# A change to a kernel

A Trainium2 kernel in raw Bass. Each change is traced through the code before it is run; then its result is given, and at the end why.

## The inputs

From the reference program:

~~~python
kernel_name = 'mk_perceiver_d2_seqx_r8_8bb12e'
~~~

The reference program's inputs, by name, type and shape:

~~~text
x: float32 [2, 128, 256]
ctx_512: float32 [2, 2048, 64]
L0_xattn_Wq: float32 [256, 256]
L0_xattn_Wkv_expand: float32 [512, 64]
L0_xattn_Wout: float32 [256, 256]
L0_attn_W_qkvz: float32 [12288, 256]
L0_attn_W_ba: float32 [64, 256]
L0_attn_conv_w: float32 [8192, 4]
L0_attn_dt_bias: float32 [32]
L0_attn_A_log: float32 [32]
L0_attn_norm_w: float32 [128]
L0_attn_W_out: float32 [256, 4096]
L0_ffn_w1: float32 [1024, 256]
L0_ffn_w2: float32 [256, 1024]
L1_xattn_Wq: float32 [2048, 256]
L1_xattn_w_kc_q: float32 [16, 128, 192]
L1_xattn_w_kc_kv: float32 [16, 128, 64]
L1_xattn_W_qr: float32 [16, 192, 64]
L1_xattn_W_kr: float32 [16, 64, 64]
L1_xattn_Wo: float32 [256, 2048]
L1_attn_W_kv_down: float32 [256, 64]
L1_attn_W_k_nope: float32 [64, 512]
L1_attn_W_k_rope: float32 [64, 256]
L1_attn_W_v: float32 [64, 512]
L1_attn_W_q_down: float32 [256, 192]
L1_attn_W_q_nope: float32 [192, 2048]
L1_attn_W_q_rope: float32 [192, 1024]
L1_attn_W_o: float32 [2048, 256]
L1_ffn_Wg: float32 [8, 256]
L1_ffn_W1: float32 [896, 256]
L1_ffn_W2: float32 [256, 896]
L1_ffn_W3: float32 [896, 256]
L1_ffn_A1: float32 [8, 32, 256]
L1_ffn_B1: float32 [8, 896, 32]
L1_ffn_A2: float32 [8, 32, 896]
L1_ffn_B2: float32 [8, 256, 32]
L1_ffn_A3: float32 [8, 32, 256]
L1_ffn_B3: float32 [8, 896, 32]
~~~

## The kernel

This version passes the check below. Parts that the changes do not touch are left out, as marked.

~~~python
from contextlib import ExitStack
import concourse.bass as bass
from concourse import mybir
F32 = mybir.dt.float32
BF16 = mybir.dt.bfloat16
U32 = mybir.dt.uint32
ALU = mybir.AluOpType
ACT = mybir.ActivationFunctionType
AX = mybir.AxisListType.X
P = 128
B = 2
D = 256
# ... lines 13 to 27 left out
KT = CTX // P
# ... lines 29 to 32 left out
C_ID = 0
# ... lines 34 to 46 left out
        self.eng, self.sem, self.n, self.at, self.per = eng, sem, 0, None, 0
# ... lines 48 to 52 left out
        self.at, self.per, self.start = i, per, self.n
# ... lines 54 to 58 left out
        self.n, self.at = self.start + self.per * turns, None
def build(nc, a, upto=6):
# ... lines 61 to 65 left out
    with ctx:
        bk = [ctx.enter_context(nc.psum_tensor(f"bank{i}", [P, 512], F32))[:] for i in range(4)]
        scores = ctx.enter_context(nc.psum_tensor("scores", [P, 4, 512], F32))
        bk += [scores[:, i, :] for i in range(4)]
        X = sb("X", [P, B, D])
# ... lines 71 to 79 left out
        ident = cst[:, C_ID:C_ID + P]
# ... lines 81 to 91 left out
        def turned(n):
# ... lines 93 to 107 left out
        def ln_tensor(n):
            nc.tensor.wait_ge(s["ln_xn"], B * (n + 1))
            for c in range(DC):
                for b in range(B):
                    last = nc.tensor.transpose(bk[7][:, c * TOK + b * P:c * TOK + (b + 1) * P],
                                               xn[:, b, c * P:(c + 1) * P], ident)
            last.then_inc(s["ln_tr"], 1)
        def ln_scalar(n):
            nc.scalar.wait_ge(s["ln_tr"], turned(n))
            nc.scalar.copy(xnT[:].rearrange("p c t -> p (c t)"), bk[7]).then_inc(s["ln_xT"], 1)
        env.update(ln_vector=ln_vector, ln_gpsimd=ln_gpsimd, ln_tensor=ln_tensor, ln_scalar=ln_scalar, turned=turned)
# ... lines 119 to 126 left out
        def prefetch(sp, stage):
# ... lines 128 to 131 left out
            elif stage == "b":
                env["w_c"]["load"](sp)
                env["w_d"]["load"](sp)
            elif stage in "de":
# ... lines 136 to 168 left out
def stage_a(nc, a, env, own):
    X, xnT, bk, ident, cst, s = (env[k] for k in ("X", "xnT", "bk", "ident", "cst", "s"))
# ... lines 171 to 186 left out
    S = sb("S", [P, B, 4, 4, P])
    nmax = sb("nmax", [P, B, 4, 4])
    sums = sb("sums", [P, B, 4, 4])
# ... lines 190 to 194 left out
    sc_mm, sc_masked, nmax_done, exp_done, tr_mm, tr_cp = (sem(n) for n in "sc_mm sc_masked nmax_done exp_done tr_mm tr_cp".split())
    rec_done, pv_mm, o_cp, ot_mm, ot_cp, y_mm = (sem(n) for n in "rec_done pv_mm o_cp ot_mm ot_cp y_mm".split())
    with nc.Block() as block:
# ... lines 198 to 214 left out
        def _(pe):
# ... lines 216 to 227 left out
            pe.wait_ge(s["ln_xT"], env["turned"](0))
# ... lines 229 to 237 left out
            for b in range(B):
                for j in range(4):
                    rows = slice(32 * j, 32 * j + 32)
# ... lines 241 to 244 left out
            for b in range(B):
                for j in range(4):
                    n = 4 * b + j
                    pe.wait_ge(exp_done, n + 1)
                    for m in range(HG):
                        last = pe.transpose(bk[n][:, m * P:(m + 1) * P], S[:, b, j, m, :], ident)
                    last.then_inc(tr_mm, 1)
# ... lines 252 to 259 left out
            for c in range(DC):
                for b in range(B):
                    last = pe.transpose(bk[1][:, c * TOK + b * P:c * TOK + (b + 1) * P], o[:, b, c * P:(c + 1) * P], ident)
# ... lines 263 to 268 left out
            last.then_inc(y_mm, 1)
        @block.scalar
        def _(act):
            env["ln_scalar"](0)
            for n in range(4):
                act.wait_ge(kq_mm, n + 1)
                dst = (kT if n < 2 else qT)[:, 2 * (n % 2):2 * (n % 2) + 2, :].rearrange("p m t -> p (m t)")
                act.copy(dst, bk[1 + n]).then_inc(kq_cp, 1)
# ... lines 277 to 284 left out
            act.copy(oT[:].rearrange("p c t -> p (c t)"), bk[1]).then_inc(ot_cp, 1)
        @block.vector
        def _(dve):
# ... lines 288 to 299 left out
            for b in range(B):
                for j in range(4):
                    n = 4 * b + j
                    dve.wait_ge(tr_mm, n + 1)
# ... lines 304 to 311 left out
            dve.wait_ge(y_mm, 1)
# ... lines 313 to 330 left out
    return w
def stage_b(nc, a, env, own):
    X, xnT, bk, ident, cst, s, mhalf = (env[k] for k in ("X", "xnT", "bk", "ident", "cst", "s", "mhalf"))
    vlink, plink, alink = env["dve_link"], env["pool_link"], env["act_link"]
    INV = G_HD ** -0.5
    EPS = 1e-6
    HB = 2 * G_V
    LOW = 4
# ... lines 339 to 345 stand in the diff
    PROBLEMS = NB * 2 * U
    def sb(name, shape, dt=F32):
        return own.enter_context(nc.sbuf_tensor("b_" + name, shape, dt))
    def two(name, shape):
        return [sb(f"{name}{x}", shape) for x in range(2)]
    def sem(name):
        env["used"].append(own.enter_context(nc.semaphore("b_" + name)))
        return env["used"][-1]
# ... lines 354 to 356 left out
    DT = sb("DT", [P, G_QK, U * P])
    beta = sb("beta", [P, G_QK, B, RATIO])
    gl = sb("gl", [P, G_QK, B, RATIO])
    ncs, csT = sb("ncs", [P, G_QK * U]), sb("csT", [G_QK * U, P])
    t1, t2, t3 = sb("t1", [P, B, G_V]), sb("t2", [P, B, G_V]), sb("t3", [P, B, G_V])
    cpad = two("cpad", [P, 4, B, TAPS - 1 + P])
    yc, qkv = two("yc", [P, 4, B, P]), two("qkv", [P, 4, B, P])
    ssq = sb("ssq", [P, 2, 2, B])
    Np, T, Vh = two("Np", [P, 2, U, P]), two("T", [P, 2, U, HALF]), two("Vh", [P, 2, U, P])
# ... lines 366 to 372 stand in the diff
    rqs, rq2 = [sb(f"rqs{k}", [P, 2, B]) for k in range(4)], [sb(f"rq2{k}", [P, 2, B]) for k in range(4)]
    nb = two("nb", [P, 2, B, RATIO])
    so, hv, hr, hsc = two("so", [P, U]), two("hv", [P, U]), two("hr", [P, U]), two("hsc", [P, U])
    cs_rows = nc.dram_tensor("b_cs", [1, G_QK * U * P], F32).ap()
    blocks = nc.dram_tensor("b_blocks", [NB, 2 * U, W, W], F32).ap()
    solved = nc.dram_tensor("b_solved", [NB, 2 * U, W, W], F32).ap()
    (ba_mm, ba_act, ba_dve, gl_done, cs_mm, cs_cp, cs_out, dt_masked, dt_done, proj_mm, pads_set, pads_cp, conv_step,
     silu_done, sq_done, kk_mm, vt_mm, z_mm, qk_mm, sz_done, vh_done, norm_var, norm_pow, norm_done, np_done, at_done,
     blk_out, blk_in, sol_done, sol_out, t_zero, t_in, t_upd, tt_last, y_mm, y_cp, tr_mm, tt_cp, zz_mm, zt_mm, tv_mm, vn_done,
     o_mm, so_done, h_var, h_pow, h_done, ht_mm, ht_cp, yp_mm, x_acc) = (sem(n) for n in (
        "ba_mm ba_act ba_dve gl_done cs_mm cs_cp cs_out dt_masked dt_done proj_mm pads_set pads_cp conv_step "
        "silu_done sq_done kk_mm vt_mm z_mm qk_mm sz_done vh_done norm_var norm_pow norm_done np_done at_done "
        "blk_out blk_in sol_done sol_out t_zero t_in t_upd tt_last y_mm y_cp tr_mm tt_cp zz_mm zt_mm tv_mm vn_done "
        "o_mm so_done h_var h_pow h_done ht_mm ht_cp yp_mm x_acc").split())
    CS_PARTS = (range(0, 1), range(1, 2), range(2, 5), range(5, PAIRS))
    cs_in = [sem(f"cs_in{k}") for k in range(len(CS_PARTS))]
    PJ, PZ, PY, YZ, ZT = [bk[0], bk[1]], bk[2], bk[3], [bk[4], bk[6]], [bk[5], bk[7]]
    KK = [PZ, PY]
    TURNS = range(-2, PAIRS)
    def quad(ap):
        return ap.rearrange("p (u k) -> p u k", u=U)
    def decay(j, x):
        return DT[:, 2 * j + x, :]
    def half(ap):
        return ap[:, 0:U * HALF].rearrange("p (u k) -> p u k", u=U)
    def mask(k):
        m = cst[:, C_LV + k * HALF:C_LV + (k + 1) * HALF].bitcast(U32)
        return m.unsqueeze(1).to_broadcast([P, U, HALF])
    def has(i):
        return 0 <= i < PAIRS
    with nc.Block() as block:
        @block.sync
        def _(sp):
            def rows_out():
                sp.wait_ge(cs_cp, 2)
                sp.dma_start(cs_rows[0].rearrange("(u f) -> u f", f=P), csT[:]).then_inc(cs_out, 16)
                sp.wait_ge(cs_out, 16)
                for k, part in enumerate(CS_PARTS):
                    first, n = 2 * U * P * part[0], 2 * U * P * len(part)
                    sp.dma_start(DT[:, 2 * part[0]:2 * part[0] + 2 * len(part), :].rearrange("p g n -> p (g n)"),
                                 cs_rows[:, first:first + n].to_broadcast([P, n])).then_inc(cs_in[k], 16)
            def blocks_out(j):
                sp.wait_ge(np_done, 2 * j + 2)
                for k in range(NB):
                    at = slice(k * W, (k + 1) * W)
                    sp.dma_start(blocks[k].rearrange("u m c -> m u c"), Np[j % 2][at, :, :, at].rearrange("p x u c -> p (x u) c")).then_inc(blk_out, 16)
                sp.wait_ge(blk_out, 16 * NB * (j + 1))
                sp.dma_start(G[:].rearrange("p m c -> p (m c)"), blocks.rearrange("k u m c -> (k u) (m c)")).then_inc(blk_in, 16)
            def blocks_back(j):
# ... lines 422 to 425 left out
                for k in range(NB):
                    at = slice(k * W, (k + 1) * W)
                    to = slice(k * W % HALF, k * W % HALF + W)
                    sp.dma_start(T[j % 2][at, :, :, to].rearrange("p x u c -> p (x u) c"), solved[k].rearrange("u c n -> c u n")).then_inc(t_in, 16)
# ... lines 430 to 459 left out
        def _(pool):
            for x in range(2):
                pool.memset(cpad[x][:], 0.0).then_inc(pads_set, 1)
                pool.memset(TT[x][:], 0.0).then_inc(pads_set, 1)
# ... lines 464 to 466 left out
            def hide(j):
# ... lines 468 to 470 left out
                t = DT[:, 2 * j:2 * j + 2, :].rearrange("p g (u k) -> p (g u) k", u=U)
                for n in range(0, 2 * U, 2):
# ... lines 473 to 478 left out
            def power(i):
                for x in range(2):
                    pool.wait_ge(h_var, 2 * i + x + 1)
                    pool.tensor_tensor(hr[x][:], hv[x][:], mhalf[:, 0:U], ALU.pow).then_inc(h_pow, 1)
            def clear(j):
                if j >= 2:
                    pool.wait_ge(y_mm, 2 * LEV * (j - 1))
                    pool.wait_ge(tr_mm, 2 * LEV * (j - 1))
                pool.memset(T[j % 2][:], 0.0).then_inc(t_zero, 1)
# ... lines 488 to 525 left out
        def _(pe):
            env["ln_tensor"](1)
            pe.wait_ge(w_in, 16)
            pe.wait_ge(s["ln_xT"], env["turned"](1))
# ... lines 530 to 534 left out
            def sums():
                flat = gl[:].rearrange("p g b r -> p (g b r)")
                pe.wait_ge(gl_done, 2)
                pe.matmul(bk[5][:, 0:G_QK * U], cst[:, C_UP:C_UP + P], flat, start=True, stop=True)
                pe.matmul(bk[6][0:G_QK * U, 0:P], flat, cst[:, C_UP:C_UP + P], start=True, stop=True).then_inc(cs_mm, 1)
# ... lines 540 to 553 left out
            def squares(j, x):
                pe.wait_ge(pads_cp, 2 * j + 2)
                pe.wait_ge(silu_done, 2 * j + x + 1)
                for q in range(2):
                    for b in range(B):
                        n = 2 * q + b
                        last = pe.transpose(PJ[x][:, n * P:(n + 1) * P], qkv[x][:, q, b, :], ident)
                last.then_inc(qk_mm, 1)
            def key_products(j, x):
# ... lines 563 to 565 left out
                elif j >= 2:
                    pe.wait_ge(sz_done, 2 * j - 2)
                elif j == 1:
# ... lines 569 to 586 left out
            def values(j, x):
                if x:
                    pe.wait_ge(vh_done, 2 * j + 1)
                elif j:
# ... lines 591 to 593 left out
                for b in range(B):
                    for r in range(RATIO):
                        u = b * RATIO + r
                        last = pe.transpose(PZ[:, u * P:(u + 1) * P], qkv[x][:, 2 + r, b, :], ident)
                last.then_inc(vt_mm, 1)
            def turn_h(i, x):
                pe.wait_ge(h_done, 2 * i + x + 1)
                for u in range(U):
                    last = pe.transpose(ZT[x][:, u * P:(u + 1) * P], hs[x][:, u, :], ident)
                last.then_inc(ht_mm, 1)
            def y_out(i):
# ... lines 605 to 607 left out
                if i:
                    pe.wait_ge(x_acc, i)
                for x in range(2):
                    pe.wait_ge(wo_in[x], 16 * i + 16)
                for b in range(B):
                    for x in range(2):
                        for r in range(RATIO):
# ... lines 615 to 663 stand in the diff
                pe.wait_ge(vh_done, 2 * i + x + 1)
                for u in range(U):
                    last = pe.matmul(YZ[x][:, u * P:(u + 1) * P], TT[x][:, u, :], Vh[i % 2][:, x, u, :], start=True, stop=True)
                last.then_inc(tv_mm, 1)
            def attend(i, x):
                pe.wait_ge(vn_done, 2 * i + x + 1)
                pe.wait_ge(at_done, 2 * i + x + 1)
                for u in range(U):
                    last = pe.matmul(ZT[x][:, u * P:(u + 1) * P], decay(i, x)[:, u * P:(u + 1) * P], vn[x][:, u, :], start=True, stop=True)
                last.then_inc(o_mm, 1)
            for i in TURNS:
                j = i + 2
                front, value, solving, behind = has(j), has(i + 1), has(i), has(i - 1)
                if front:
                    project(j, 0)
                if i == -2:
# ... lines 680 to 687 stand in the diff
                    turn_h(i - 1, 0)
                    turn_h(i - 1, 1)
                if solving:
                    level_turn(i, 0, 0)
                    level_turn(i, 0, 1)
# ... lines 693 to 726 stand in the diff
                    key_products(j, 0)
                if solving:
                    attend(i, 0)
                    attend(i, 1)
            turn_h(PAIRS - 1, 0)
            turn_h(PAIRS - 1, 1)
            y_out(PAIRS - 1)
        @block.scalar
        def _(act):
# ... lines 736 to 744 left out
            def sums():
                act.wait_ge(cs_mm, 1)
                act.copy(csT[:], bk[6][0:G_QK * U, 0:P]).then_inc(cs_cp, 1)
                act.activation(ncs[:], bk[5][:, 0:G_QK * U], ACT.Copy, scale=-1.0).then_inc(cs_cp, 1)
            def decays(j):
# ... lines 750 to 752 left out
                for x in range(2):
                    for u in range(U):
                        t = decay(j, x)[:, u * P:(u + 1) * P]
                        n = (2 * j + x) * U + u
                        last = act.activation(t, t, ACT.Exp, bias=ncs[:, n:n + 1])
                last.then_inc(dt_done, 1)
            def pads(j, x):
                act.wait_ge(proj_mm, 2 * j + x + 1)
                for k in range(2):
                    last = act.copy(cpad[x][:, 2 * k:2 * k + 2, :, TAPS - 1:].rearrange("p c b t -> p (c b) t"),
# ... lines 763 to 787 left out
            def turn_h(i, x):
                act.wait_ge(ht_mm, 2 * i + x + 1)
                act.activation(hT[x][:], quad(ZT[x]), ACT.Copy, scale=normw[:, 0:1]).then_inc(ht_cp, 1)
            def outputs(i, x):
                act.wait_ge(o_mm, 2 * i + x + 1)
                for u in range(U):
                    last = act.activation(yc[x][:, 2 + u // 2, u % 2, :], quad(ZT[x])[:, u, :], ACT.Square, accum_out=so[x][:, u:u + 1])
                last.then_inc(so_done, 1)
            def level_y(i, k, x):
                act.wait_ge(y_mm, 2 * LEV * i + 2 * k + x + 1)
                if k < LEV - 1:
                    act.copy(Ys[x][:], half(YZ[x])).then_inc(y_cp, 1)
                else:
# ... lines 801 to 811 stand in the diff
                front, value, solving, behind = has(j), has(i + 1), has(i), has(i - 1)
                for x in range(2):
                    if behind:
                        outputs(i - 1, x)
                if front:
                    pads(j, 0)
                if i == -2:
                    sums()
                if solving:
                    gates(i, 0)
                    level_y(i, 0, 0)
                    level_y(i, 0, 1)
# ... lines 824 to 840 left out
                if solving:
                    for x in range(2):
                        level_y(i, 1, x)
# ... lines 844 to 846 left out
                if solving:
                    for x in range(2):
                        level_turn(i, 2, x)
                        level_y(i, 2, x)
# ... lines 851 to 867 left out
        def _(dve):
# ... lines 869 to 910 left out
            def keys(j):
                dve.wait_ge(dt_done, j + 1)
                if j >= 2:
                    dve.wait_ge(y_mm, 2 * LEV * (j - 1))
                for n, x in enumerate((1, 0)):
                    dve.wait_ge(kk_mm, 2 * j + n + 1)
                    for b in range(B):
                        for r in range(RATIO):
                            u = b * RATIO + r
                            last = dve.scalar_tensor_tensor(Np[j % 2][:, x, u, :], KK[x][:, (2 * b + 1) * P:(2 * b + 2) * P], nb[j % 2][:, x, b, r:r + 1],
# ... lines 921 to 924 left out
                    dve.wait_ge(np_done, 2 * j + 2)
                    t = quad(decay(j, x))
                    for b in range(B):
                        pair = t[:, b * RATIO:(b + 1) * RATIO, :]
                        last = dve.tensor_tensor(pair, KK[x][:, 2 * b * P:(2 * b + 1) * P].unsqueeze(1).to_broadcast([P, RATIO, P]),
                                                 pair, ALU.mult)
                    last.then_inc(at_done, 1)
# ... lines 932 to 941 stand in the diff
            def weight(i, x):
                dve.wait_ge(tv_mm, 2 * i + x + 1)
                dve.tensor_tensor(vn[x][:], quad(YZ[x]), nb[i % 2][:, x].rearrange("p b r -> p (b r)").unsqueeze(2).to_broadcast([P, U, P]),
                                  ALU.mult).then_inc(vn_done, 1)
            def variance(i, x):
                dve.wait_ge(so_done, 2 * i + x + 1)
                vlink(dve.tensor_tensor(hv[x][:].rearrange("p (b r) -> p b r", b=B), so[x][:].rearrange("p (b r) -> p b r", b=B),
                                        rq2[i % 4][:, x, :].unsqueeze(2).to_broadcast([P, B, RATIO]), ALU.mult))
                dve.tensor_scalar(hv[x][:], hv[x][:], EPS, None, ALU.add).then_inc(h_var, 1)
            def heads(i, x):
# ... lines 952 to 954 left out
                for u in range(U):
                    last = dve.scalar_tensor_tensor(hs[x][:, u, :], quad(ZT[x])[:, u, :], hsc[x][:, u:u + 1], sz[i % 2][x][:, u, :],
                                                    ALU.mult, ALU.mult)
                last.then_inc(h_done, 1)
            for i in TURNS:
# ... lines 960 to 971 left out
                if solving:
                    update(i, 0, 0)
                    update(i, 0, 1)
# ... lines 975 to 978 left out
                if solving:
                    update(i, 1, 0)
                    update(i, 1, 1)
# ... lines 982 to 1003 left out
def stage_c(nc, a, env, own):
# ... lines 1005 to 1022 left out
    xq_done, tr_mm, tr_cp, h_mm, h_done, f_done, y_mm, idb = (sem(n) for n in "xq_done tr_mm tr_cp h_mm h_done f_done y_mm idb".split())
    TOT = [bk[1][:, 0:1], bk[7][:, 0:1]]
    with nc.Block() as block:
# ... lines 1026 to 1034 left out
        def _(act):
# ... lines 1036 to 1041 left out
            act.wait_ge(tr_mm, 1)
            act.copy(xqT[:, 0:DC, :].rearrange("p c t -> p (c t)"), bk[0].bitcast(BF16)[:, 0:DC * TOK]).then_inc(tr_cp, 1)
# ... lines 1044 to 1051 left out
            for n in range(2):
                act.wait_ge(tr_mm, 2 + n)
                act.copy(xqT[:, 4 * n:4 * n + 4, :].rearrange("p c t -> p (c t)"), bk[n].bitcast(BF16)).then_inc(tr_cp, 1)
        @block.tensor
        def _(pe):
# ... lines 1057 to 1065 left out
            last.then_inc(tr_mm, 1)
# ... lines 1067 to 1075 left out
            for n in range(2):
# ... lines 1077 to 1080 left out
                last.then_inc(tr_mm, 1)
# ... lines 1082 to 1087 left out
            last.then_inc(y_mm, 1)
        @block.vector
        def _(dve):
            dve.tensor_copy(identb[:], cst[:, C_ID:C_ID + P]).then_inc(idb, 1)
            env["ln_vector"](2)
            def quantise(k, src, n, first, end, turn):
                bs = slice(first, end)
# ... lines 1095 to 1124 left out
            dve.wait_ge(y_mm, 1)
            for b in range(B):
                link(dve.scalar_tensor_tensor(X[:, b, :], bk[6][:, b * D:(b + 1) * D], f[:, 1, b:b + 1], X[:, b, :], ALU.mult, ALU.add))
def early_d(a, sb, sb_bc, sem, nc, link):
# ... lines 1129 to 1139 left out
    def rotate_latents(quarter):
        HL = LAT // 2
        t = slice(quarter * KT // 4, (quarter + 1) * KT // 4)
        at, half = slice(quarter % 2 * KT // 4, (quarter % 2 + 1) * KT // 4), quarter // 2
# ... lines 1144 to 1149 left out
        nc.gpsimd.tensor_tensor(w["KV"][:, :, at, half, :].rearrange("p b t d -> p t b d"), w["raw"][:, t], w["swapped"][:, t],
                                ALU.add).then_inc(w["kv_done"], 1)
    w.update(load=load, rotate_latents=rotate_latents)
    return w
def stage_d(nc, a, env, own):
    X, xnT, bk, ident, cst, s, scores = (env[k] for k in ("X", "xnT", "bk", "ident", "cst", "s", "scores"))
# ... lines 1156 to 1162 left out
    def two(name, shape, dt=F32):
        return [sb(f"{name}{x}", shape, dt) for x in range(2)]
# ... lines 1165 to 1168 left out
    KM = two("KM", [P, CTX // 2])
    qh, wc = sb("qh", [P, TOK]), sb("wc", [XQ, 2, P])
    r1, r2, qr = sb("r1", [XQ, 2, TOK]), sb("r2", [XQ, 2, TOK]), sb("qr", [XQ, 2, TOK])
    Q = two("Q", [P, TOK])
    Pr = two("Pr", [P, CTX])
    Pt = [sb(f"Pt{g}", [P, 4, P]) for g in range(KG)]
    nm2, negm, sums, total, rc = sb("nm2", [P, B, 2]), sb("negm", [P, B]), sb("sums", [P, B, 2]), sb("total", [P, B]), two("rc", [P, B])
    recb, ctxT = two("recb", [P, TOK]), sb("ctxT", [P, X_H, TOK])
    wkv, wo, wlo = sb("wkv", [X_K, X_H, 2, LAT]), sb("wo", [P, X_H, D]), sb("wlo", [P, X_H, D])
    (tail_in, kt_mm, kt_act, kt_dve, f1_mm, f1_cp, f2_mm, rope_done, f3_mm, q_done, low_mm, high_mm, max_done, exp_done, rc_done,
     tr_mm, pt_low, pt_high, pv_mm, rc_out, rb_in, ev_done, w_mm, w_cp, y_mm) = (sem(n) for n in (
         "tail_in kt_mm kt_act kt_dve f1_mm f1_cp f2_mm rope_done f3_mm q_done low_mm high_mm max_done exp_done rc_done "
         "tr_mm pt_low pt_high pv_mm rc_out rb_in ev_done w_mm w_cp y_mm").split())
# ... lines 1182 to 1187 left out
    with nc.Block() as block:
        @block.sync
        def _(sp):
            sp.dma_start(wo[:], a["d_wo"]).then_inc(tail_in, 16)
            for half in range(2):
                sp.dma_start(wkv[:, :, half, :], a["d_wkv"]).then_inc(tail_in, 16)
# ... lines 1194 to 1212 left out
        def _(pe):
            pe.wait_ge(env["w_d"]["kv_done"], 4)
            for k in range(4):
                for j in range(4):
                    last = pe.transpose(KB[k][:, j * P:(j + 1) * P], KV[:, k // 2, 4 * (k % 2) + j].rearrange("p h d -> p (h d)"), ident)
                last.then_inc(kt_mm, 1)
            env["ln_tensor"](3)
            pe.wait_ge(s["ln_xT"], env["turned"](3))
            def front1(h):
# ... lines 1222 to 1229 left out
                for half in range(2):
                    last = pe.matmul(FB[0:XQ, TOK + half * P:TOK + (half + 1) * P].rearrange("p (b d) -> p b d", b=B),
                                     w64[x][:, half * XQ:(half + 1) * XQ],
                                     w64[x][:, X_CQ:].unsqueeze(1).to_broadcast([X_R, B, LAT]), start=True, stop=True)
                last.then_inc(f1_mm, 1)
            def front2(h):
                x = h % 2
                pe.wait_ge(f1_cp, h + 1)
                for half in range(2):
                    last = pe.matmul(FB[0:XQ, half * TOK:(half + 1) * TOK], w128[x][:, DC * X_K + half * XQ:DC * X_K + (half + 1) * XQ],
                                     qh[:], start=True, stop=True)
                last.then_inc(f2_mm, 1)
            def front3(h):
                pe.wait_ge(rope_done, h + 1)
                for half in range(2):
                    last = pe.matmul(FB[:, 0:TOK], wc[:, half, :], qr[:, half, :], start=(half == 0), stop=(half == 1))
# ... lines 1246 to 1254 left out
            def score(n):
# ... lines 1256 to 1262 left out
                tok = slice(b * P, (b + 1) * P)
                for k in range(2):
                    keys = slice(k * 512, (k + 1) * 512)
                    for rows, half, done in ((slice(0, LAT), 0, low_mm), (slice(LAT, P), 1, high_mm)):
                        pe.matmul(scores[:, 2 * k + half, :], Q[h % 2][rows, tok], KM[b][rows, keys], start=True, stop=True).then_inc(done, 1)
            def turn(m, g):
# ... lines 1269 to 1271 left out
                for j in range(4):
                    last = pe.transpose(TP[g % 2][:, j * P:(j + 1) * P], Pr[m % 2][:, (4 * g + j) * P:(4 * g + j + 1) * P], ident)
                last.then_inc(tr_mm, 1)
            def weigh(m):
# ... lines 1276 to 1278 left out
                q = slice(b * P, (b + 1) * P)
                for k in range(2):
                    pe.wait_ge(pt_cp[0], 2 * m + k + 1)
                    pe.wait_ge(pt_cp[1], 2 * m + k + 1)
                    for j in range(4):
                        for half in range(2):
                            last = pe.matmul(CT[half * LAT:(half + 1) * LAT, q], KV[:, b, 4 * k + j, half, :], Pt[2 * k + half][:, j, :],
# ... lines 1286 to 1288 left out
            def project(h):
# ... lines 1290 to 1296 left out
                if h == X_H - 1:
                    last.then_inc(y_mm, 1)
# ... lines 1299 to 1328 left out
        def _(act):
            for k in range(2):
                act.wait_ge(kt_mm, 2 * k + 1)
                act.copy(KM[k][:, 0:512], KB[2 * k]).then_inc(kt_act, 1)
            env["ln_scalar"](3)
            def front3(h):
                act.wait_ge(f3_mm, h + 1)
                act.copy(Q[h % 2][:], FB[:, 0:TOK]).then_inc(q_done, 1)
            def fold(k):
                act.wait_ge(w_mm, k + 1)
                act.copy(wlo[:, 2 * k:2 * k + 2, :].rearrange("p h n -> p (h n)"), FB).then_inc(w_cp, 1)
            def turn(m, groups):
                for g in groups:
                    act.wait_ge(tr_mm, 4 * m + g + 1)
                    act.copy(Pt[g][:].rearrange("p j q -> p (j q)"), TP[g % 2]).then_inc(pt_cp[g % 2], 1)
            front3(0)
            for n in range(UNITS):
# ... lines 1346 to 1351 left out
                for k in range(2):
                    keys = slice(k * CTX // 2, (k + 1) * CTX // 2)
# ... lines 1354 to 1359 left out
        def _(dve):
# ... lines 1361 to 1364 left out
            def rotate(h):
# ... lines 1366 to 1370 left out
                for half in range(2):
                    last = dve.tensor_tensor(r2[:, half, :], q[:, 1 - half, :], sq[:, half, :], ALU.mult)
# ... lines 1373 to 1385 left out
            def turn(m):
                for g in range(2):
                    dve.wait_ge(tr_mm, 4 * m + g + 1)
# ... lines 1389 to 1418 left out
            dve.wait_ge(y_mm, 1)
            xs = X[:].rearrange("p b d -> p (b d)")
            link(dve.tensor_tensor(xs, xs, FB, ALU.add))
def early_e(a, sb, sem):
# ... lines 1423 to 1430 left out
    def load(sp):
# ... lines 1432 to 1434 left out
        for twice in range(2):
            sp.dma_start(w["wkr"][:, :, 0, twice, :], kr).then_inc(w["w_in"], 16)
            for half in range(2):
                sp.dma_start(w["wkr"][:, :, 1, twice, half * RH:(half + 1) * RH], kr[:, :, (1 - half) * RH:(2 - half) * RH]).then_inc(w["w_in"], 16)
        for c in range(2):
            qr = a["e_wqr"][:, c, :].rearrange("p (h e) -> p h e", h=E_H)
            sp.dma_start(w["wqr"][:, c, 0], qr).then_inc(w["w_in"], 16)
            for half in range(2):
                sp.dma_start(w["wqr"][:, c, 1, :, half * RH:(half + 1) * RH], qr[:, :, (1 - half) * RH:(2 - half) * RH]).then_inc(w["w_in"], 16)
# ... lines 1444 to 1446 left out
def stage_e(nc, a, env, own):
    X, xnT, bk, ident, cst, s = (env[k] for k in ("X", "xnT", "bk", "ident", "cst", "s"))
# ... lines 1449 to 1453 left out
    def two(name, shape):
        return [sb(f"{name}{x}", shape) for x in range(2)]
# ... lines 1456 to 1462 left out
    knT = two("knT", [P, TOK])
    krT = [two(f"krT{x}", [P, TOK]) for x in range(2)]
    qnT, qrT = two("qnT", [P, E_REP, TOK]), two("qrT", [P, NP, TOK])
    r1, r2 = sb("r1", [P, TOK]), sb("r2", [P, TOK])
    S, PT, oT = (two(n, [P, E_REP, P]) for n in ("S", "PT", "oT"))
    nmax, sums, rec = (two(n, [P, E_REP]) for n in ("nmax", "sums", "rec"))
    (kz, c_mm, c_cp, v_mm, v_cp, kn_mm, kr_mm, qn_mm, qr_mm, kn_cp, kr_cp, qn_cp, qr_cp, sc_mm, masked, nmax_done, exp_done,
     rec_done, norm_done, tr_mm, tr_cp, pv_mm, pv_cp, y_mm, x_acc) = (sem(n) for n in (
         "kz c_mm c_cp v_mm v_cp kn_mm kr_mm qn_mm qr_mm kn_cp kr_cp qn_cp qr_cp sc_mm masked nmax_done exp_done "
         "rec_done norm_done tr_mm tr_cp pv_mm pv_cp y_mm x_acc").split())
    KN, KR, QN, QR, SC = bk[0], bk[1], [bk[2], bk[3]], [bk[4], bk[5]], [bk[6], bk[7]]
    scale = (E_NOPE + E_ROPE) ** -0.5
    with nc.Block() as block:
# ... lines 1476 to 1485 left out
        def _(pe):
            env["ln_tensor"](4)
            pe.wait_ge(w_in, 16 * w["loads"])
            pe.wait_ge(s["ln_xT"], env["turned"](4))
            for c in range(DC):
                pe.matmul(KN[0:LAT, 0:TOK], wkvd[:, c, :], xnT[:, c, :], start=(c == 0), stop=(c == DC - 1))
            for half in range(2):
                for c in range(DC):
                    last = pe.matmul(KR[0:QH, half * TOK:(half + 1) * TOK], wqd[:, c, half * QH:(half + 1) * QH], xnT[:, c, :],
# ... lines 1495 to 1529 left out
            for n in range(E_KV):
# ... lines 1531 to 1536 left out
                for b in range(B):
                    if n:
                        pe.wait_ge(pv_cp, B * (n - 1) + b + 1)
                    tok = slice(b * P, (b + 1) * P)
# ... lines 1541 to 1547 left out
                for b in range(B):
                    pe.wait_ge(norm_done, B * n + b + 1)
                    for j in range(E_REP):
                        last = pe.transpose(SC[b][:, j * P:(j + 1) * P], S[b][:, j, :], ident)
                    last.then_inc(tr_mm, 1)
# ... lines 1553 to 1562 left out
                last.then_inc(y_mm, 1)
        @block.scalar
        def _(act):
            env["ln_scalar"](4)
            act.wait_ge(c_mm, 1)
            act.copy(kvcT[:], KN[0:LAT, 0:TOK]).then_inc(c_cp, 1)
            act.copy(qcT[:].rearrange("p c t -> p (c t)"), KR[0:QH, :]).then_inc(c_cp, 1)
            for b in range(B):
                act.wait_ge(v_mm, b + 1)
                act.copy(v[:, b, :], SC[b]).then_inc(v_cp, 1)
            def copies(n):
# ... lines 1574 to 1577 left out
                act.copy(knT[x][:], KN[:, 0:TOK]).then_inc(kn_cp, 1)
                for k in range(NP):
                    act.wait_ge(qn_mm, NP * n + k + 1)
                    act.copy(qnT[x][:, 2 * k:2 * k + 2, :].rearrange("p h t -> p (h t)"), QN[k]).then_inc(qn_cp, 1)
            copies(0)
            for n in range(E_KV):
# ... lines 1584 to 1591 left out
                for b in range(B):
                    act.wait_ge(pv_mm, B * n + b + 1)
                    if n:
                        act.wait_ge(y_mm, n)
                    act.copy(oT[b][:].rearrange("p j q -> p (j q)"), SC[b]).then_inc(pv_cp, 1)
        @block.vector
        def _(dve):
# ... lines 1599 to 1622 left out
            for n in range(E_KV):
                for b in range(B):
                    if n:
                        dve.wait_ge(tr_mm, B * (n - 1) + b + 1)
# ... lines 1627 to 1639 left out
                for b in range(B):
                    dve.wait_ge(tr_mm, B * n + b + 1)
# ... lines 1642 to 1644 left out
                dve.wait_ge(y_mm, n + 1)
# ... lines 1646 to 1662 left out
def stage_f(nc, a, env, own):
    X, xnT, bk, ident, cst, s = (env[k] for k in ("X", "xnT", "bk", "ident", "cst", "s"))
# ... lines 1665 to 1675 left out
    nm, sums, rs = sb("nm", [P, B]), sb("sums", [P, B]), sb("rs", [P, B])
# ... lines 1677 to 1686 left out
    (lg_mm, nm_done, ex_done, mk_done, mt_mm, mt_cp, a_mm, am_done, base_mm, base_cp, x1_mm, x3_mm, h1_done, h3_done, g_done, gated,
     rw_done, rw_mm, rw_cp, x2_done, x2s_done, a2_mm, a2_done, ams_done, y_mm) = (sem(n) for n in (
         "lg_mm nm_done ex_done mk_done mt_mm mt_cp a_mm am_done base_mm base_cp x1_mm x3_mm h1_done h3_done g_done gated "
         "rw_done rw_mm rw_cp x2_done x2s_done a2_mm a2_done ams_done y_mm").split())
# ... lines 1691 to 1693 left out
    with nc.Block() as block:
# ... lines 1695 to 1698 left out
        def _(pe):
            env["ln_tensor"](5)
            pe.wait_ge(w_in, 16 * w["loads"])
            pe.wait_ge(s["ln_xT"], env["turned"](5))
# ... lines 1703 to 1714 left out
            for e in range(EC):
                for kb in range(M_K * B):
                    last = pe.transpose(bk[e][:, kb * P:(kb + 1) * P], mk[:, kb].rearrange("p e r -> p (e r)")[:, e * P:(e + 1) * P], ident)
                last.then_inc(mt_mm, 1)
            pe.wait_ge(mt_cp, EC)
            for f in range(FCH):
                cols = slice(f * P, (f + 1) * P)
# ... lines 1722 to 1735 left out
                if f == 0:
                    pe.wait_ge(rw_done, 1)
                    for k in range(M_K):
                        for b in range(B):
                            last = pe.matmul(bk[7][:, (k * B + b) * P:(k * B + b + 1) * P], rw[:, k, b:b + 1].to_broadcast([P, P]), ident,
# ... lines 1741 to 1749 left out
            for b in range(B):
                t = slice(b * P, (b + 1) * P)
# ... lines 1752 to 1754 left out
            for b in range(B):
                t = slice(b * P, (b + 1) * P)
# ... lines 1757 to 1759 left out
                last.then_inc(y_mm, 1)
        @block.scalar
        def _(act):
# ... lines 1763 to 1768 left out
            for e in range(EC):
                act.wait_ge(mt_mm, e + 1)
                act.copy(mkT[:, e, :], bk[e]).then_inc(mt_cp, 1)
            for f in range(FCH):
# ... lines 1773 to 1775 left out
                act.copy(base[f % 2][:].rearrange("p k t -> p (k t)"), bk[f % 2]).then_inc(base_cp, 1)
                act.wait_ge(h1_done, f + 1)
                act.activation(g1[f % 2][:], g1[f % 2][:], ACT.Silu).then_inc(g_done, 1)
                if f == 0:
                    act.wait_ge(rw_mm, 1)
                    act.copy(rwt[:], bk[7]).then_inc(rw_cp, 1)
        @block.vector
        def _(dve):
# ... lines 1784 to 1832 left out
            for b in range(B):
                dve.wait_ge(y_mm, b + 1)
                link(dve.tensor_tensor(X[:, b, :], bk[b][:, 0:D], X[:, b, :], ALU.add))
def _constants():
# ... lines 1837 to 1850 left out
    for half in range(2):
        cs = np.cos(ang[:, half * XQ:(half + 1) * XQ]).T
        sn = np.sin(ang[:, half * XQ:(half + 1) * XQ]).T * (-1.0 if half == 0 else 1.0)
        for b in range(B):
            c[0:XQ, C_CQ + half * TOK + b * P:C_CQ + half * TOK + (b + 1) * P] = cs
            c[0:XQ, C_SQ + half * TOK + b * P:C_SQ + half * TOK + (b + 1) * P] = sn
    theta = (1.0 / 10000.0 ** (np.arange(0, E_ROPE, 2, dtype=np.float32) / E_ROPE)).astype(np.float32)
    ang = i[:, None].astype(np.float32) * theta[None, :]
    cs, sn = np.cos(ang).T, np.sin(ang).T
# ... lines 1860 to 1872 left out
def kernel(**inputs):
# ... lines 1874 to 1885 left out
    arrays = {
        "x": t["x"], "cst": cst, "rope": rope,
        "a_ctxT": ctx[:, 0:P].transpose(2, 0, 1),
        "a_wq": _kmajor(t["L0_xattn_Wq"].T), "a_wkv": t["L0_xattn_Wkv_expand"].T, "a_wo": _kmajor(t["L0_xattn_Wout"].T),
# ... lines 1890 to 1892 left out
        "b_wo": t["L0_attn_W_out"].T.reshape(G_QK, RATIO, P, D).transpose(0, 2, 1, 3).reshape(G_QK, P, RATIO * D),
        "b_wba": _kmajor(ba.T),
        "b_dt": t["L0_attn_dt_bias"].reshape(1, G_V), "b_alog": t["L0_attn_A_log"].reshape(1, G_V),
        "b_norm": t["L0_attn_norm_w"].reshape(P, 1),
        "c_w1": _kmajor(t["L0_ffn_w1"].T), "c_w2": _kmajor(t["L0_ffn_w2"].T),
# ... lines 1898 to 1902 left out
        "d_wo": t["L1_xattn_Wo"].T.reshape(X_H, X_K, D).transpose(1, 0, 2),
# ... lines 1904 to 1908 left out
        "f_wg": _kmajor(t["L1_ffn_Wg"].T),
        "f_w1": _kmajor(t["L1_ffn_W1"].T), "f_w3": _kmajor(t["L1_ffn_W3"].T), "f_w2": _kmajor(t["L1_ffn_W2"].T),
        "f_a1": _kmajor(t["L1_ffn_A1"].reshape(M_E * M_R, D).T), "f_a3": _kmajor(t["L1_ffn_A3"].reshape(M_E * M_R, D).T),
        "f_b1": _kmajor(t["L1_ffn_B1"].transpose(0, 2, 1).reshape(M_E * M_R, M_F)),
        "f_b3": _kmajor(t["L1_ffn_B3"].transpose(0, 2, 1).reshape(M_E * M_R, M_F)),
        "f_a2": _kmajor(t["L1_ffn_A2"].reshape(M_E * M_R, M_F).T),
# ... lines 1915 to 1925 left out
~~~

## The check

Each version is built for the chip and then run in the instruction-level simulator with its race detector on. The run must end, and the outputs must be finite and agree with the reference within bounds. A version can fail by a data race, a semaphore race, a deadlock, NaN or inf, wrong values, a read of memory that it has not written, or a refusal by the build. The simulator fills memory that was never written with NaN and refuses most reads of bytes that still belong to an earlier tile.

## Change 1, to the kernel above

~~~diff
--- before.py
+++ after.py
@@ -339,7 +339,7 @@
     LEV = LEVELS - LOW
     LAST = LEVELS - 1
     HALF = P // 2
-    DIAG = (slice(0, HALF), slice(HALF, P))
+    SIDE = (slice(0, HALF), slice(HALF, P))
     W = 1 << LOW
     NB = P // W
     U = 4
@@ -366,7 +366,7 @@
     G, S, tmp = (sb(n, [PROBLEMS, W, W]) for n in ("G", "S", "tmp"))
     TT, vn, hs, hT = (two(n, [P, U, P]) for n in ("TT", "vn", "hs", "hT"))
     sz = [two(f"sz{k}", [P, U, P]) for k in range(2)]
-    Tt, Ys = two("Tt", [P, U, HALF]), two("Ys", [P, U, HALF])
+    Tt, Ys = two("Tt", [P, 2, 2, HALF]), two("Ys", [P, U, HALF])
     carrier = sb("carrier", [P, 2 * LEV])
     m8, r8 = sb("m8", [P, 2, 2, B]), sb("r8", [P, 2, 2, B])
     r2, vi = sb("r2", [P, 2, B]), sb("vi", [P, 2, B])
@@ -615,49 +615,50 @@
                             last = pe.matmul(PY[:, b * D:(b + 1) * D], hT[x][:, b * RATIO + r, :], wo[x][:, r, :],
                                              start=(x + r == 0), stop=(x + r == 2))
                 last.then_inc(yp_mm, 1)
-            def level_y(i, k, x):
-                last_level = k == LEV - 1
+            def diagonal_y(i, k, b):
                 if k == 0:
                     pe.wait_ge(t_in, 16 * NB * (i + 1))
                     pe.wait_ge(np_done, 2 * i + 2)
                     if i:
-                        pe.wait_ge(vn_done, 2 * (i - 1) + x + 1)
-                elif not last_level:
-                    pe.wait_ge(t_upd, 4 * i + 2 * (k - 1) + x + 1)
-                n, t = Np[i % 2], T[i % 2]
-                for u in range(U):
-                    to = slice(u * HALF, (u + 1) * HALF)
-                    if not last_level:
-                        for q in DIAG:
-                            last = pe.matmul(YZ[x][q, to], n[q, x, u, q], t[q, x, u, :], start=True, stop=True)
-                    else:
-                        last = pe.matmul(YZ[x][HALF:, to], n[:HALF, x, u, HALF:], t[:HALF, x, u, :],
-                                         start=True, stop=True)
+                        pe.wait_ge(vn_done, 2 * (i - 1) + b + 1)
+                else:
+                    pe.wait_ge(t_upd, 4 * i + 2 * k)
+                p = SIDE[b]
+                for n in range(U):
+                    for side in range(2):
+                        x, u = n // 2, n % 2 * 2 + side
+                        last = pe.matmul(half(YZ[b])[SIDE[side], n, :], Np[i % 2][p, x, u, p], T[i % 2][p, x, u, :], start=True, stop=True)
                 last.then_inc(y_mm, 1)
+            def diagonal_z(i, k, side):
+                n = 2 * LEV * i + 2 * k + 2
+                pe.wait_ge(y_cp, n)
+                pe.wait_ge(tt_cp, n)
+                p = SIDE[side]
+                for n in range(U):
+                    for b in range(2):
+                        last = pe.matmul(half(YZ[side])[SIDE[b], n, :], Tt[n // 2][p, n % 2, b, :], Ys[b][p, n, :], start=True, stop=True)
+                last.then_inc(zz_mm, 1)
             def level_turn(i, k, x):
                 if k == 0:
                     if i:
                         pe.wait_ge(ht_cp, 2 * (i - 1) + x + 1)
                 else:
-                    pe.wait_ge(t_upd, 4 * i + 2 * (k - 1) + x + 1)
+                    pe.wait_ge(t_upd, 4 * i + 2 * k)
+                for v in range(2):
+                    last = pe.transpose(ZT[x][:, v * P:(v + 1) * P], T[i % 2][:, x, 2 * v:2 * v + 2, :].rearrange("p u k -> p (u k)"), ident)
+                last.then_inc(tr_mm, 1)
+            def last_y(i, x):
+                pe.wait_ge(t_upd, 4 * i + 4)
                 for u in range(U):
-                    to = slice(u * HALF, (u + 1) * HALF)
-                    pe.transpose(ZT[x][:HALF, to], T[i % 2][:HALF, x, u, :], ident[:HALF, :HALF])
-                    last = pe.matmul(ZT[x][HALF:, to], T[i % 2][HALF:, x, u, :], ident[HALF:, HALF:], start=True, stop=True)
-                last.then_inc(tr_mm, 1)
-            def level_z(i, k, x):
-                n = 2 * LEV * i + 2 * k + x + 1
+                    last = pe.matmul(half(YZ[x])[HALF:, u, :], Np[i % 2][:HALF, x, u, HALF:], T[i % 2][:HALF, x, u, :], start=True, stop=True)
+                last.then_inc(y_mm, 1)
+            def last_z(i, x):
+                n = 2 * LEV * i + 2 * (LEV - 1) + x + 1
                 pe.wait_ge(y_cp, n)
                 pe.wait_ge(tt_cp, n)
                 for u in range(U):
-                    to = slice(u * HALF, (u + 1) * HALF)
-                    if k < LEV - 1:
-                        for q in DIAG:
-                            last = pe.matmul(YZ[x][q, to], Tt[x][q, u, :], Ys[x][q, u, :], start=True, stop=True)
-                    else:
-                        last = pe.matmul(YZ[x][:HALF, to], Ys[x][HALF:, u, :], TT[x][HALF:, u, HALF:],
-                                         start=True, stop=True)
-                last.then_inc(zz_mm if k < LEV - 1 else zt_mm, 1)
+                    last = pe.matmul(half(YZ[x])[:HALF, u, :], Ys[x][HALF:, u, :], TT[x][HALF:, u, HALF:], start=True, stop=True)
+                last.then_inc(zt_mm, 1)
             def apply(i, x):
                 pe.wait_ge(pads_set, 4)
                 pe.wait_ge(tt_last, 2 * i + x + 1)
@@ -680,8 +681,8 @@
                     sums()
                 if solving:
                     gate(i, 0)
-                    level_y(i, 0, 0)
-                    level_y(i, 0, 1)
+                    diagonal_y(i, 0, 0)
+                    diagonal_y(i, 0, 1)
                 if front:
                     project(j, 1, range(0, 2))
                 if behind:
@@ -693,34 +694,34 @@
                 if value:
                     values(i + 1, 0)
                 if solving:
-                    level_z(i, 0, 0)
-                    level_z(i, 0, 1)
+                    diagonal_z(i, 0, 0)
+                    diagonal_z(i, 0, 1)
                 if front:
                     project(j, 1, range(2, 4))
                 if value:
                     values(i + 1, 1)
                 if solving:
                     for x in range(2):
-                        level_y(i, 1, x)
+                        diagonal_y(i, 1, x)
                         level_turn(i, 1, x)
                 if behind:
                     y_out(i - 1)
                 if solving:
-                    level_z(i, 1, 0)
-                    level_z(i, 1, 1)
+                    diagonal_z(i, 1, 0)
+                    diagonal_z(i, 1, 1)
                 if front:
                     squares(j, 0)
                 if solving:
                     gate(i, 1)
                     for x in range(2):
                         level_turn(i, 2, x)
-                        level_y(i, 2, x)
+                        last_y(i, x)
                 if front:
                     squares(j, 1)
                     key_products(j, 1)
                 if solving:
-                    level_z(i, 2, 0)
-                    level_z(i, 2, 1)
+                    last_z(i, 0)
+                    last_z(i, 1)
                     apply(i, 0)
                     apply(i, 1)
                 if front:
@@ -801,11 +802,14 @@
                     act.copy(Ys[x][HALF:], half(YZ[x])[HALF:]).then_inc(y_cp, 1)
             def level_turn(i, k, x):
                 act.wait_ge(tr_mm, 2 * LEV * i + 2 * k + x + 1)
+                turned = ZT[x][:, 0:2 * P].rearrange("p (v b k) -> p v b k", v=2, b=2)
                 if k < LEV - 1:
-                    act.copy(Tt[x][:], half(ZT[x])).then_inc(tt_cp, 1)
+                    act.copy(Tt[x][:], turned).then_inc(tt_cp, 1)
                 else:
-                    act.copy(TT[x][HALF:, :, HALF:], half(ZT[x])[HALF:])
-                    act.copy(TT[x][:HALF, :, :HALF], half(ZT[x])[:HALF]).then_inc(tt_cp, 1)
+                    for b in (1, 0):
+                        for side in range(2):
+                            last = act.copy(TT[x][SIDE[b], side:U:2, SIDE[b]], turned[SIDE[side], :, b, :])
+                    last.then_inc(tt_cp, 1)
             act.wait_ge(pads_set, 4)
             for i in TURNS:
                 j = i + 2
@@ -932,10 +936,10 @@
             def add_y(i):
                 dve.wait_ge(yp_mm, i + 1)
                 dve.tensor_tensor(X[:].rearrange("p b d -> p (b d)"), X[:].rearrange("p b d -> p (b d)"), PY, ALU.add).then_inc(x_acc, 1)
-            def update(i, k, x):
-                dve.wait_ge(zz_mm, 2 * (LEV - 1) * i + 2 * k + x + 1)
-                dve.memset(carrier[:, 2 * k + x:2 * k + x + 1], 0.0)
-                dve.copy_predicated(T[i % 2][:, x], mask(k), half(YZ[x])).then_inc(t_upd, 1)
+            def update(i, k, side):
+                dve.wait_ge(zz_mm, 2 * (LEV - 1) * i + 2 * k + side + 1)
+                dve.memset(carrier[:, 2 * k + side:2 * k + side + 1], 0.0)
+                dve.copy_predicated(T[i % 2].rearrange("p x (v s) k -> p s (x v) k", s=2)[:, side], mask(k), half(YZ[side])).then_inc(t_upd, 1)
             def corner(i, x):
                 dve.wait_ge(zt_mm, 2 * i + x + 1)
                 dve.tensor_copy(TT[x][:HALF, :, HALF:], half(YZ[x])[:HALF]).then_inc(tt_last, 1)
~~~

### Trace

1. The diff, hunk by hunk.
- `DIAG` becomes `SIDE`, with the same two slices.
- `Tt` goes from [P,4,64] to [P,2,2,64]: the same 1024 bytes per partition.
- On the PE, `level_y` splits into `diagonal_y` and `last_y`, and `level_z` into `diagonal_z` and `last_z`. `level_turn` becomes full 128x128 transposes. This touches YZ (banks 4, 6), ZT (banks 5, 7), and semaphores y_mm, tr_mm, zz_mm, zt_mm, t_upd, y_cp, tt_cp.
- The call sites are renamed with positions unchanged.
- ACT `level_turn` reads ZT through `turned`, and at the last level writes `TT` in four copies.
- DVE `update` writes T by `side` across both x instead of by x.

2. Constants. P=128 suggests LEVELS=7, so LEV=3; the calls with k=0, 1 and 2 (the last) agree. T is [P,2,4,64] and Np is [P,2,4,128].

3. Does the transpose give what `diagonal_z` expects? The input `T[:, x, 2v:2v+2, :]` flattens to 128 columns, index side*64+k. The output partition is side*64+k, and column v*128 + b*64 + r. After `act.copy(Tt[x][:], turned)`, Tt[x][side*64+k, v, b, r] = T[b*64+r, x, 2v+side, k]. Both sides of the copy are [128,2,2,64].

4. `diagonal_y(i,k,b)`, n=0..3: x=n//2, u=2(n%2)+side. For n=3, side=1 this is x=1, u=3; for n=1, side=0 it is x=0, u=2. All eight (x,u) pairs appear once. lhsT is Np[p,x,u,p], 64x64, and rhs is T[p,x,u,:], 64x64, both on partitions SIDE[b]. The output `half(YZ[b])[SIDE[side], n, :]` is 64x64. ACT copies it unchanged to Ys[b], so Ys[b][side*64+k, n, c] is block b's product for that pair. Every partition and all 256 columns are written before that copy.

5. `diagonal_z(i,k,side)`: lhsT `Tt[n//2][p, n%2, b, :]` has rows k and columns r, and holds T of block b, pair (n//2, 2(n%2)+side). rhs `Ys[b][p, n, :]` has the same rows k. Output YZ[side][b*64+r, n, c] is the sum over k of T[b,r,k] times Y[b,k,c], the old formula. Both operands lie on SIDE[side]. The local `n` is first a count and then a loop index, but the waits are issued before the reuse.

6. Does `update` put n back in the right place? T as "p x (v s) k -> p s (x v) k": x has stride 256, v has stride 128 and count 2, so (x v) is one step of 128, count 4. Index n=2x+v, as in step 5. `[:, side]` gives [128,4,64], matching `mask(k)` and `half(YZ[side])`. The mask is the same for every u, so reordering does not disturb it. All operands start at partition 0, so no quadrant mismatch arises. The call is on the tensor `T[i % 2]` without `[:]`, where printed SBUF code usually indexes first. The deciding class is not printed, and the Trainium skill does not say; this stays a small build risk.

7. Row tiles in one bank. The Trainium skill's PSUM page says different row tiles may not write the same bank at once. `diagonal_y` with b uses row tile b only and writes only YZ[b]; `diagonal_z` with side uses row tile side and only YZ[side]. Within a call the two column halves are different quadrants. Transposes use all rows and write ZT[x] alone. `last_y` uses rows 0:64 into YZ[x][64:], `last_z` uses rows 64:128 into YZ[x][:64], and between them `pe.wait_ge(y_cp, n)` stands, which follows y_mm.

8. Bank sharing with ACT and DVE. `diagonal_z(i,k,0)` waits y_cp and tt_cp at 6i+2k+2, so ACT has left both YZ banks. While DVE reads YZ[0] in `update(i,k,0)`, of the two YZ banks the PE writes YZ[1] only. `diagonal_y(i,1,0)` waits t_upd at 4i+2, both updates. At i=0 that is 2; at i=1 it is 6, after the four of i=0. While ACT copies YZ[0], the PE writes ZT[0] and YZ[1].

9. Does `update(i,k,0)` overwrite T while it is still read? It writes both x halves after one zz_mm. Readers of T at level k are `diagonal_y` and `level_turn` for both values, all issued before `diagonal_z`. Matmuls complete in program order, so zz_mm covers them. `diagonal_z` itself reads Tt and Ys, not T. zz_mm rises by 4 per pair, matching `2 * (LEV - 1) * i`.

10. Next-level reads. `level_turn(i,1,x)` waits 4i+2; `level_turn(i,2,x)` and `last_y` wait 4i+4. Waiting on one update would have been too little now that each covers half the u values; none does so. ACT overwrites Tt and Ys at level 1 after tr_mm and y_mm, which follow the level 0 z products on the PE.

11. First level of a pair. `diagonal_y(i,0,0)` waits t_in and np_done 2i+2, which cover both x, then vn_done 2(i-1)+b+1 for bank YZ[b], whose last reader is `weight(i-1,b)`. `level_turn(i,0,x)` waits ht_cp for ZT[x]; T was already waited for. T is memset in full, so the transposes read no unwritten bytes.

12. Last level. turned[SIDE[side], :, b, :] is [64,2,64]; TT[x][SIDE[b], side:4:2, SIDE[b]] is [64,2,64], u = side, side+2. It gives TT[b*64+k, 2v+side, b*64+r] = T[b*64+r, x, 2v+side, k], the old block-diagonal transpose. When b differs from side, ACT moves data from partitions 0:64 to 64:128 or back; each operand takes its own partition start from dim 0, at 0 or 64. tt_cp is raised by the last of four copies in a strict FIFO, so `last_z` sees all of TT[64:, :, 64:]. The corner stays DVE's.

13. Slot reuse across pairs. `keys` and `clear` wait y_mm and tr_mm at 6(j-1). Per pair y_mm rises 2+2+2 and tr_mm 2+2+2, so pair j-2 is complete. `last_y` came after t_upd 4i+4, so T's updates are done too.

14. Deadlock. The stronger wait of `diagonal_z(i,0,0)` needs `level_turn(i,0,1)` on ACT, whose PE input is issued earlier. ACT's lines 824 to 840 are left out; no printed ACT wait names zz_mm. The DVE updates are adjacent, and the PE issues both z products before waiting on t_upd, so no cycle shows. Unprinted uses of `DIAG` cannot be checked; the printed ones are all replaced.

15. Weighing. Indices, counts and banks agree throughout. The riskiest new access is `update(i,k,0)`, writing both x of T on a single zz_mm; it is closed by PE order, together with `pe.wait_ge(t_upd, 4 * i + 2 * k)` for the next reads. What remains is builder acceptance of the rearrange on a bare tensor and of the stepped slice. The forecast is a pass.

Verdict before the run: it passes the check (chance of passing: 82 in 100).

### Result

The version passed the check. It also gave the right result on a Trainium2 chip.

## Why change 1 passed

A near version failed with a data race:

~~~text
PsumBankConflict: PSUM bank conflict (core 0): PE WRITE(scores) and the earlier PE WRITE(scores) both use PSUM bank 4, partitions 0-31, and nothing orders them: the earlier instruction is PE instruction #209 and engine PE is only synchronized with PE instructions through #196. PSUM collision: two Tensor Engine matmuls from different row tiles (stationary operands at SBUF partitions 0 and 64, tiling mode 64x64) write the same PSUM bank quadrant (partitions 0-63 and 0-63) without ordering. The PE array runs different row tiles of one tiling mode concurrently; on trn2 this is NRT error 1004 (PSUM_COLLISION) at 4 or more fp32 columns per matmul and silently wrong sums at 1-2 columns.
[cut]
~~~

From that version to this one (the hunks that bear on the fault; 7 others are left out):

~~~diff
--- before.py
+++ after.py
@@ -341,5 +341,4 @@
     HALF = P // 2
     SIDE = (slice(0, HALF), slice(HALF, P))
-    DIAG = ((0, 0), (1, 1), (0, 1), (1, 0))
     W = 1 << LOW
     NB = P // W
@@ -619,23 +616,27 @@
                                              start=(x + r == 0), stop=(x + r == 2))
                 last.then_inc(yp_mm, 1)
-            def level_y(i, k, x):
-                last_level = k == LEV - 1
+            def diagonal_y(i, k, b):
                 if k == 0:
                     pe.wait_ge(t_in, 16 * NB * (i + 1))
                     pe.wait_ge(np_done, 2 * i + 2)
                     if i:
-                        pe.wait_ge(vn_done, 2 * (i - 1) + x + 1)
-                elif not last_level:
-                    pe.wait_ge(t_upd, 4 * i + 2 * (k - 1) + x + 1)
-                n, t = Np[i % 2], T[i % 2]
-                if not last_level:
-                    for v in range(2):
-                        for side, b in DIAG:
-                            u, p = 2 * v + side, SIDE[b]
-                            last = pe.matmul(quarter(YZ[x])[SIDE[side], v, b, :], n[p, x, u, p], t[p, x, u, :], start=True, stop=True)
+                        pe.wait_ge(vn_done, 2 * (i - 1) + b + 1)
                 else:
-                    for u in range(U):
-                        last = pe.matmul(half(YZ[x])[HALF:, u, :], n[:HALF, x, u, HALF:], t[:HALF, x, u, :], start=True, stop=True)
+                    pe.wait_ge(t_upd, 4 * i + 2 * k)
+                p = SIDE[b]
+                for n in range(U):
+                    for side in range(2):
+                        x, u = n // 2, n % 2 * 2 + side
+                        last = pe.matmul(half(YZ[b])[SIDE[side], n, :], Np[i % 2][p, x, u, p], T[i % 2][p, x, u, :], start=True, stop=True)
                 last.then_inc(y_mm, 1)
+            def diagonal_z(i, k, side):
+                n = 2 * LEV * i + 2 * k + 2
+                pe.wait_ge(y_cp, n)
+                pe.wait_ge(tt_cp, n)
+                p = SIDE[side]
+                for n in range(U):
+                    for b in range(2):
+                        last = pe.matmul(half(YZ[side])[SIDE[b], n, :], Tt[n // 2][p, n % 2, b, :], Ys[b][p, n, :], start=True, stop=True)
+                last.then_inc(zz_mm, 1)
             def level_turn(i, k, x):
                 if k == 0:
@@ -643,21 +644,20 @@
                         pe.wait_ge(ht_cp, 2 * (i - 1) + x + 1)
                 else:
-                    pe.wait_ge(t_upd, 4 * i + 2 * (k - 1) + x + 1)
+                    pe.wait_ge(t_upd, 4 * i + 2 * k)
                 for v in range(2):
                     last = pe.transpose(ZT[x][:, v * P:(v + 1) * P], T[i % 2][:, x, 2 * v:2 * v + 2, :].rearrange("p u k -> p (u k)"), ident)
                 last.then_inc(tr_mm, 1)
-            def level_z(i, k, x):
-                n = 2 * LEV * i + 2 * k + x + 1
+            def last_y(i, x):
+                pe.wait_ge(t_upd, 4 * i + 4)
+                for u in range(U):
+                    last = pe.matmul(half(YZ[x])[HALF:, u, :], Np[i % 2][:HALF, x, u, HALF:], T[i % 2][:HALF, x, u, :], start=True, stop=True)
+                last.then_inc(y_mm, 1)
+            def last_z(i, x):
+                n = 2 * LEV * i + 2 * (LEV - 1) + x + 1
                 pe.wait_ge(y_cp, n)
                 pe.wait_ge(tt_cp, n)
-                if k < LEV - 1:
-                    for v in range(2):
-                        for side, b in DIAG:
-                            p = SIDE[side]
-                            last = pe.matmul(half(YZ[x])[SIDE[b], 2 * v + side, :], Tt[x][p, v, b, :], Ys[x][p, v, b, :], start=True, stop=True)
-                else:
-                    for u in range(U):
-                        last = pe.matmul(half(YZ[x])[:HALF, u, :], Ys[x][HALF:, u // 2, u % 2, :], TT[x][HALF:, u, HALF:], start=True, stop=True)
-                last.then_inc(zz_mm if k < LEV - 1 else zt_mm, 1)
+                for u in range(U):
+                    last = pe.matmul(half(YZ[x])[:HALF, u, :], Ys[x][HALF:, u, :], TT[x][HALF:, u, HALF:], start=True, stop=True)
+                last.then_inc(zt_mm, 1)
             def apply(i, x):
                 pe.wait_ge(pads_set, 4)
@@ -936,8 +937,8 @@
                 dve.wait_ge(yp_mm, i + 1)
                 dve.tensor_tensor(X[:].rearrange("p b d -> p (b d)"), X[:].rearrange("p b d -> p (b d)"), PY, ALU.add).then_inc(x_acc, 1)
-            def update(i, k, x):
-                dve.wait_ge(zz_mm, 2 * (LEV - 1) * i + 2 * k + x + 1)
-                dve.memset(carrier[:, 2 * k + x:2 * k + x + 1], 0.0)
-                dve.copy_predicated(T[i % 2][:, x], mask(k), half(YZ[x])).then_inc(t_upd, 1)
+            def update(i, k, side):
+                dve.wait_ge(zz_mm, 2 * (LEV - 1) * i + 2 * k + side + 1)
+                dve.memset(carrier[:, 2 * k + side:2 * k + side + 1], 0.0)
+                dve.copy_predicated(T[i % 2].rearrange("p x (v s) k -> p s (x v) k", s=2)[:, side], mask(k), half(YZ[side])).then_inc(t_upd, 1)
             def corner(i, x):
                 dve.wait_ge(zt_mm, 2 * i + x + 1)
~~~

The riskiest place is two 64-row tiles writing one bank quadrant. The PSUM skill page forbids it between different row tiles, and Tensor Engine issue order does not cure it.

The near version's `DIAG = ((0, 0), (1, 1), (0, 1), (1, 0))` put every product of one x into `YZ[x]`. In `level_y`, (side 0, b 0) reads rows 0-63 and (side 0, b 1) reads rows 64-127, both writing partitions 0-63 of `YZ[x]`. `level_z` repeats it: (0, 0) and (1, 0) both write `SIDE[0]`. The message names bank 4, which is `YZ[0]`, stationary partitions 0 and 64, and outputs 0-63. It does not say which function; `level_y` is likely, being first.

This version picks the bank by the row tile. `p = SIDE[b]` goes with `half(YZ[b])`, and `p = SIDE[side]` with `half(YZ[side])`, so each diagonal call uses one row tile per bank, its outputs in different column halves. Where the row tile of a bank does change, a wait stands between. `last_y` for x = 1 writes `YZ[1]` from rows 0-63 only after `pe.wait_ge(t_upd, 4 * i + 4)`, and `last_z` follows `y_cp`.

The regrouping by side forces `update` to write both x of T, and `pe.wait_ge(t_upd, 4 * i + 2 * k)` waits for both updates.

The trace in hindsight. Step 7 decided it: one row tile per bank in each diagonal call. It leaves out the change from `diagonal_z` (rows 64-127 into `YZ[1]`) to `last_y` (rows 0-63), which `pe.wait_ge(t_upd, 4 * i + 4)` closes.

Step 13 is false in "`keys` and `clear` wait y_mm and tr_mm": only `clear` waits for both. The printed `keys` waits for `y_mm` at `2 * LEV * (j - 1)` = 6(j-1), enough because `level_turn` does not read Np.

Step 2 guessed LEVELS=7. Step 14 rested on left-out ACT lines. The pass settles the two build doubts that step 15 lists, the rearrange on a bare tensor (step 6) and the stepped slice. The chip run gave the right result too.

To carry over. When 64-row matmuls of one tiling mode are regrouped over PSUM banks, list stationary rows, bank and output partitions for each, and require one row tile per bank quadrant, or a wait or an explicit drain that covers the earlier write.
